# A change to a kernel

A Trainium2 kernel in Tile. Each change is traced through the code before it is run; then its result is given, and at the end why.

## The inputs

The reference program's inputs, by name, type and shape:

~~~text
L0_attn_x: float32 [4, 2048, 256]
L0_attn_in_proj_w: float32 [1024, 256]
L0_attn_conv_w: float32 [512, 1, 4]
L0_attn_conv_b: float32 [512]
L0_attn_x_proj_w: float32 [96, 512]
L0_attn_dt_proj_w: float32 [512, 64]
L0_attn_dt_proj_b: float32 [512]
L0_attn_A_log: float32 [512, 16]
L0_attn_out_proj_w: float32 [256, 512]
L0_ffn_Wg_DN: float32 [256, 8]
L0_ffn_Wl1_ND2H: float32 [8, 256, 1024]
L0_ffn_Wl2_NHD: float32 [8, 512, 256]
L0_c: float32 [4, 256]
L0_wmod: float32 [256, 1536]
~~~

## The kernel

This version passes the check below.

~~~python
from contextlib import ExitStack
import numpy as np
import concourse.bacc as bacc
import concourse.bass as bass
import concourse.tile as tile
from concourse import mybir
from concourse._compat import with_exitstack
from concourse.bass_utils import run_bass_kernel_spmd
F32 = mybir.dt.float32
I32 = mybir.dt.int32
AF = mybir.ActivationFunctionType
ALU = mybir.AluOpType
AX = mybir.AxisListType
P = 128
B, L, D = 4, 2048, 256
DI = 512
NS = 16
RK = 64
NE = 8
NR = NE - 1
H = 512
HC = H // P
T = 512
NT = T // P
NCH = L // T
KD = D // P
G = DI // P
NQ = 4
NJ = 4
EPS = 1e-5
@with_exitstack
def tile_block(ctx: ExitStack, tc: tile.TileContext, x, wi_t, conv_w, conv_b, xp_t, dt_t, a_log, wo_t,
               wg, w1, w2, c_t, wmod, out):
    nc = tc.nc
    mul, add, sub = ALU.mult, ALU.add, ALU.subtract
    NC = B * NCH
    groups = []
    for b in range(B):
        groups.append((b * NCH, NCH))
    GT = NCH * NT
    CAP = GT * P
    CAPP = CAP + P
    NTG = GT + NR - 1
    const = ctx.enter_context(tc.tile_pool(name="const", bufs=1))
    io = ctx.enter_context(tc.tile_pool(name="io", bufs=2))
    wk = ctx.enter_context(tc.tile_pool(name="wk", bufs=2))
    drm = ctx.enter_context(tc.tile_pool(name="drm", bufs=2, space=bass.MemoryType.DRAM))
    pmm = ctx.enter_context(tc.tile_pool(name="pmm", bufs=3, space=bass.MemoryType.PSUM))
    pda = ctx.enter_context(tc.tile_pool(name="pda", bufs=2, space=bass.MemoryType.PSUM))
    py = ctx.enter_context(tc.tile_pool(name="py", bufs=1, space=bass.MemoryType.PSUM))
    def mm_tile(name):
        return pmm.tile([P, 512], F32, tag="mm", name=name)
    ident = const.tile([P, P], F32, name="ident")
    nc.vector.memset(ident, 1.0)
    nc.gpsimd.affine_select(ident, ident, pattern=[[-1, P]], compare_op=ALU.is_equal, fill=0.0, base=0,
                            channel_multiplier=1)
    ones = const.tile([P, P], F32, name="ones")
    nc.vector.memset(ones, 1.0)
    tri = const.tile([P, P], F32, name="tri")
    nc.gpsimd.affine_select(tri, ones, pattern=[[1, P]], compare_op=ALU.is_gt, fill=0.0, base=0,
                            channel_multiplier=-1)
    ssum = const.tile([P, 32], F32, name="ssum")
    nc.vector.reduce_sum(ssum, ident.rearrange("p (n d) -> p d n", n=4), axis=AX.X)
    prio = const.tile([P, NR], F32, name="prio")
    ebase = const.tile([P, NR], F32, name="ebase")
    for i in range(NR):
        nc.vector.memset(prio[:, i : i + 1], float(NR - i))
        nc.vector.memset(ebase[:, i : i + 1], float(i * CAPP))
    tstep = const.tile([P, GT], F32, name="tstep")
    for i in range(GT):
        nc.vector.memset(tstep[:, i : i + 1], float(i * P))
    slot = const.tile([P, NTG], F32, name="slot")
    for i in range(NTG):
        nc.vector.memset(slot[:, i : i + 1], float(i))
    mhalf = const.tile([P, NT], F32, name="mhalf")
    nc.vector.memset(mhalf, -0.5)
    zero = const.tile([P, D], F32, name="zero")
    nc.vector.memset(zero, 0.0)
    a_sb = const.tile([P, G, NQ, NJ], F32, name="a_sb")
    nc.sync.dma_start(a_sb.rearrange("p g q j -> p (g q j)"), a_log)
    nc.scalar.activation(a_sb, a_sb, AF.Exp)
    nc.vector.tensor_scalar_mul(a_sb, a_sb, -1.0)
    cw = const.tile([P, G, 4], F32, name="cw")
    nc.sync.dma_start(cw, conv_w)
    cb = const.tile([P, G], F32, name="cb")
    nc.sync.dma_start(cb, conv_b)
    wi = const.tile([P, KD, 2 * DI], F32, name="wi")
    nc.sync.dma_start(wi, wi_t.rearrange("(k p) m -> p k m", p=P))
    xp = const.tile([P, G, 96], F32, name="xp")
    nc.sync.dma_start(xp, xp_t.rearrange("(g p) m -> p g m", p=P))
    nc.vector.tensor_scalar_mul(xp[:, :, 0:RK], xp[:, :, 0:RK], 0.5)
    nc.vector.tensor_scalar_mul(xp[:, :, RK : RK + NS], xp[:, :, RK : RK + NS], 0.25)
    nc.vector.tensor_scalar_mul(xp[:, :, RK + NS :], xp[:, :, RK + NS :], 0.5)
    dtw = const.tile([RK + 1, DI], F32, name="dtw")
    nc.sync.dma_start(dtw, dt_t)
    dts = const.tile([RK + 1, T], F32, name="dts")
    nc.vector.memset(dts[RK : RK + 1, :], 1.0)
    wgs = const.tile([P, KD, NE], F32, name="wgs")
    nc.sync.dma_start(wgs, wg.rearrange("(k p) n -> p k n", p=P))
    halo = const.tile([P, G, 3], F32, name="halo")
    hst = const.tile([P, G, NQ, NJ], F32, name="hst")
    wog = const.tile([P, G, D], F32, name="wog")
    cs = const.tile([P, KD, B], F32, name="cs")
    nc.sync.dma_start(cs, c_t.rearrange("(k p) b -> p k b", p=P))
    cth = const.tile([P, KD, B], F32, name="cth")
    nc.scalar.activation(cth, cs, AF.Tanh, scale=0.5)
    nc.vector.scalar_tensor_tensor(cth, cth, 1.0, cs, op0=add, op1=mul)
    nc.vector.tensor_scalar_mul(cth, cth, 0.5)
    modt = const.tile([P, 4, KD, B], F32, name="modt")
    gdr = drm.tile([2, B, D], F32, name="gdr", bufs=1)
    for mi, part in enumerate((0, 1, 3, 4)):
        wm = io.tile([P, 1024], F32, tag="xt", name=f"wm{part}").rearrange("p (k m) -> p k m", k=4)[:, 0:KD, :]
        nc.sync.dma_start(wm, wmod[:, part * D : (part + 1) * D].rearrange("(k p) m -> p k m", p=P))
        ps = mm_tile(f"psmod{part}")
        for h in range(KD):
            for k in range(KD):
                nc.tensor.matmul(ps[:, h * B : (h + 1) * B], wm[:, k, h * P : (h + 1) * P], cth[:, k, :],
                                 start=k == 0, stop=k == KD - 1)
        nc.vector.tensor_scalar_add(modt[:, mi].rearrange("p k b -> p (k b)"), ps[:, 0 : KD * B],
                                    1.0 if part in (1, 4) else 0.0)
    for gi, part in enumerate((2, 5)):
        wm = io.tile([P, 1024], F32, tag="xt", name=f"wm{part}").rearrange("p (k m) -> p k m", k=4)[:, 0:KD, :]
        nc.sync.dma_start(wm, wmod[:, part * D : (part + 1) * D].rearrange("(k p) m -> p k m", p=P))
        ps = mm_tile(f"psg{part}")[0:B, 0:D]
        for k in range(KD):
            nc.tensor.matmul(ps, cth[:, k, :], wm[:, k, :], start=k == 0, stop=k == KD - 1)
        gt = wk.tile([P, 512], F32, tag="th", name=f"gt{part}")[0:B, 0:D]
        nc.vector.tensor_scalar(gt, ps, 0.0, 2.0, op0=ALU.is_ge, op1=mul)
        gm = wk.tile([P, 512], F32, tag="q", name=f"gm{part}", bufs=3)[0:B, 0:D]
        nc.vector.tensor_copy(gm, ps)
        nc.vector.scalar_tensor_tensor(gm, gm, -1.0, gm, op0=mul, op1=ALU.max)
        nc.vector.tensor_scalar_max(gm, gm, 0.25)
        nc.vector.scalar_tensor_tensor(gm, gt, -1.0, gm, op0=add, op1=mul)
        nc.sync.dma_start(gdr[gi], gm)
    w1s = const.tile([P, KD, 2 * H], F32, name="w1s")
    w2s = const.tile([P, HC, D], F32, name="w2s")
    nc.sync.dma_start(w1s, w1[NR].rearrange("(k p) m -> p k m", p=P))
    nc.sync.dma_start(w2s, w2[NR].rearrange("(h p) d -> p h d", p=P))
    gb = {}
    def norm(xt, n, inplace):
        st6 = wk.tile([P, NT, 6], F32, tag="st6", name=f"st6{n}")
        mv = wk.tile([P, NT, 2], F32, tag="mv", name=f"mv{n}")
        rs = wk.tile([P, NT], F32, tag="rs", name=f"rs{n}")
        xh = xt if inplace else io.tile([P, NT, D], F32, tag="xt", name=f"xh{n}")
        for t in range(NT):
            nc.vector.bn_stats(st6[:, t, :], xt[:, t, :])
            nc.vector.bn_aggr(mv[:, t, :], st6[:, t, :])
        nc.vector.tensor_scalar_add(rs, mv[:, :, 1], EPS)
        nc.gpsimd.tensor_tensor(rs, rs, mhalf, op=ALU.pow)
        for t in range(NT):
            nc.vector.tensor_scalar(xh[:, t, :], xt[:, t, :], mv[:, t, 0:1], rs[:, t : t + 1], op0=sub, op1=mul)
        return xh
    def modulate(xh, which, b, n, tag):
        hf = wk.tile([P, KD, T], F32, tag=tag, name=f"hf{n}", bufs=1)
        for k in range(KD):
            pt = mm_tile(f"pt{n}_{k}")
            for t in range(NT):
                nc.tensor.transpose(pt[:, t * P : (t + 1) * P], xh[:, t, k * P : (k + 1) * P], ident)
            nc.scalar.activation(hf[:, k, :], pt, AF.Identity, scale=modt[:, which + 1, k, b : b + 1],
                                 bias=modt[:, which, k, b : b + 1])
        return hf
    def in_proj(ps, col, s):
        for k in range(KD):
            nc.tensor.matmul(ps, wi[:, k, col : col + P], s["h1"][:, k, :], start=k == 0, stop=k == KD - 1)
    def phase_a(c, s):
        b, ci = divmod(c, NCH)
        r0 = c * T
        def a_norm():
            if ci == 0:
                nc.vector.memset(halo, 0.0)
            xt = io.tile([P, NT, D], F32, tag="xt", name=f"xt{c}")
            nc.sync.dma_start(xt, x[r0 : r0 + T, :].rearrange("(t p) d -> p t d", p=P))
            s["h1"] = modulate(norm(xt, f"a{c}", True), 0, b, f"a{c}", "h1")
            s["u"] = wk.tile([P, G, T], F32, tag="u", name=f"u{c}", bufs=1)
            s["r2"] = wk.tile([P, G, T], F32, tag="r2", name=f"r2{c}", bufs=1)
        def a_conv(g):
            def f():
                ps = mm_tile(f"xs{c}_{g}")
                in_proj(ps, g * P, s)
                xs = wk.tile([P, T + 3], F32, tag="xs", name=f"xs_{c}_{g}", bufs=1)
                nc.gpsimd.tensor_copy(xs[:, 0:3], halo[:, g, :])
                nc.scalar.activation(xs[:, 3:], ps, AF.Copy)
                nc.gpsimd.tensor_copy(halo[:, g, :], xs[:, T:])
                xc = wk.tile([P, T], F32, tag="xc", name=f"xc{c}_{g}")
                nc.scalar.activation(xc, ps, AF.Identity, scale=cw[:, g, 3:4], bias=cb[:, g : g + 1])
                for k in (2, 1, 0):
                    nc.vector.scalar_tensor_tensor(xc, xs[:, k : k + T], cw[:, g, k : k + 1], xc, op0=mul, op1=add)
                th = wk.tile([P, T], F32, tag="tha", name=f"tha{c}_{g}", bufs=1)
                nc.scalar.activation(th, xc, AF.Tanh, scale=0.5)
                nc.vector.scalar_tensor_tensor(s["u"][:, g, :], th, 1.0, xc, op0=add, op1=mul)
            return f
        def a_res(g):
            def f():
                ps = mm_tile(f"res{c}_{g}")
                in_proj(ps, DI + g * P, s)
                th = wk.tile([P, T], F32, tag="tha", name=f"thr{c}_{g}", bufs=1)
                nc.scalar.activation(th, ps, AF.Tanh, scale=0.5)
                nc.vector.scalar_tensor_tensor(s["r2"][:, g, :], th, 1.0, ps, op0=add, op1=mul)
            return f
        def a_xproj():
            u = s["u"]
            ps = mm_tile(f"xp{c}")
            for g in range(G):
                nc.tensor.matmul(ps[0:96, :], xp[:, g, :], u[:, g, :], start=g == 0, stop=g == G - 1)
            nc.scalar.activation(dts[0:RK, :], ps[0:RK, :], AF.Copy)
            bc = wk.tile([P, T], F32, tag="xc", name=f"bc{c}")
            nc.scalar.activation(bc[RK:96, :], ps[RK:96, :], AF.Copy)
            bcd = drm.tile([2 * NS, T], F32, tag="bcd", name=f"bcd{c}")
            nc.sync.dma_start(bcd, bc[RK:96, :])
            for nm, o in (("br", 0), ("cr", NS)):
                t_ = wk.tile([P, NQ, T], F32, tag=nm, name=f"{nm}{c}", bufs=1)
                s[nm] = t_
                for n4 in range(4):
                    nc.sync.dma_start(
                        t_[n4 * 32 : (n4 + 1) * 32],
                        bcd[o : o + NS, :].rearrange("(q n) t -> n q t", n=4)[n4 : n4 + 1].to_broadcast([32, NQ, T]))
        def a_dt():
            u = s["u"]
            dd = drm.tile([DI, T], F32, tag="dd", name=f"dd{c}")
            du = drm.tile([DI, T], F32, tag="du", name=f"du{c}")
            dl = wk.tile([P, G, T], F32, tag="dl", name=f"dl{c}", bufs=1)
            ab = wk.tile([P, G, T], F32, tag="ab", name=f"ab{c}", bufs=1)
            for g in range(G):
                ps = mm_tile(f"dt{c}_{g}")
                nc.tensor.matmul(ps, dtw[:, g * P : (g + 1) * P], dts, start=True, stop=True)
                nc.scalar.activation(ab[:, g, :], ps, AF.Abs)
                nc.scalar.activation(dl[:, g, :], ps, AF.Relu)
            nc.scalar.activation(ab, ab, AF.Exp, scale=-1.0)
            nc.scalar.activation(ab, ab, AF.Ln, bias=1.0)
            nc.gpsimd.tensor_tensor(dl, dl, ab, op=add)
            nc.sync.dma_start(dd.rearrange("(g p) t -> p g t", p=P), dl)
            nc.gpsimd.tensor_tensor(u, dl, u, op=mul)
            nc.sync.dma_start(du.rearrange("(g p) t -> p g t", p=P), u)
            s["dd"], s["du"] = dd, du
        return ([(a_norm, 2)] + [(a_conv(g), 1) for g in range(G)] + [(a_xproj, 1), (a_dt, 2)]
                + [(a_res(g), 1) for g in range(G)])
    def phase_b(c, s):
        b, ci = divmod(c, NCH)
        def load(g, jp):
            for nm in ("dd", "du"):
                t_ = wk.tile([P, 2, T], F32, tag="r" + nm, name=f"r{nm}{c}_{g}_{jp}", bufs=3)
                r0 = g * P + jp * 64
                src = s[nm][r0 : r0 + 64, :].rearrange("(j d) t -> d j t", j=2)
                for n4 in range(4):
                    nc.sync.dma_start(t_[n4 * 32 : (n4 + 1) * 32], src)
                s["r" + nm, g, jp] = t_
        def unit(g, q):
            def f():
                if q == 0:
                    if g == 0:
                        s["yg"] = wk.tile([P, G, T], F32, tag="yg", name=f"yg{c}", bufs=1)
                        load(0, 0)
                        load(0, 1)
                    s["y"] = py.tile([P, T], F32, tag="y", name=f"y{c}_{g}")
                hts = []
                for jp in range(2):
                    rd, ru = s["rdd", g, jp], s["rdu", g, jp]
                    hs = wk.tile([P, 2, T], F32, tag="hs", name=f"hs{c}_{g}_{q}_{jp}", bufs=4)
                    nc.gpsimd.tensor_tensor(hs, ru, s["br"][:, q, None, :].to_broadcast([P, 2, T]), op=mul)
                    da = pda.tile([P, 2, T], F32, tag="da", name=f"da{c}_{g}_{q}_{jp}")
                    for jj in range(2):
                        j = jp * 2 + jj
                        nc.scalar.activation(da[:, jj, :], rd[:, jj, :], AF.Exp, scale=a_sb[:, g, q, j : j + 1])
                    for jj in range(2):
                        j = jp * 2 + jj
                        nc.vector.tensor_tensor_scan(da[:, jj, :], da[:, jj, :], hs[:, jj, :],
                                                     0.0 if ci == 0 else hst[:, g, q, j : j + 1], op0=mul, op1=add)
                    if ci + 1 < NCH:
                        nc.vector.tensor_copy(hst[:, g, q, jp * 2 : jp * 2 + 2], da[:, :, T - 1])
                    nc.vector.tensor_tensor(hs, da, s["cr"][:, q, None, :].to_broadcast([P, 2, T]), op=mul)
                    hts.append(hs)
                    if q == 3 and g + 1 < G:
                        load(g + 1, jp)
                for j in range(NJ):
                    nc.tensor.matmul(s["y"][32 * j : 32 * (j + 1), :], ssum, hts[j // 2][:, j % 2, :], start=q == 0,
                                     stop=q == NQ - 1, tile_position=(0, 32 * j))
            return f
        def gate(g):
            def f():
                nc.vector.tensor_tensor(s["yg"][:, g, :], s["y"], s["r2"][:, g, :], op=mul)
            return f
        st = []
        for g in range(G):
            st += [(unit(g, q), 1) for q in range(NQ)] + [(gate(g), 0.1)]
        return st
    def phase_c(c, s, gr):
        b, ci = divmod(c, NCH)
        gi = c - gr["c0"]
        def c_out():
            if ci == 0:
                ga = wk.tile([P, D], F32, tag="ga", name=f"ga{b}", bufs=1)
                nc.sync.dma_start(ga, gdr[0, b : b + 1, :].to_broadcast([P, D]))
                gb[b] = wk.tile([P, D], F32, tag="gb", name=f"gb{b}", bufs=2)
                nc.sync.dma_start(gb[b], gdr[1, b : b + 1, :].to_broadcast([P, D]))
                st = io.tile([P, G, D], F32, tag="xt", name=f"wo{c}")
                nc.sync.dma_start(st, wo_t.rearrange("(g p) d -> p g d", p=P))
                nc.gpsimd.tensor_tensor(st, st, ga[:, None, :].to_broadcast([P, G, D]), op=mul)
                nc.gpsimd.tensor_scalar(wog, st, 0.5, None, op0=mul)
            xr = io.tile([P, NT, D], F32, tag="xt", name=f"xr{c}")
            nc.sync.dma_start(xr, x[c * T : (c + 1) * T, :].rearrange("(t p) d -> p t d", p=P))
            for tp in range(NT // 2):
                ps = mm_tile(f"po{c}_{tp}").rearrange("p (t d) -> p t d", t=2)
                for t in range(2):
                    for g in range(G):
                        tt = tp * 2 + t
                        nc.tensor.matmul(ps[:, t, :], s["yg"][:, g, tt * P : (tt + 1) * P], wog[:, g, :],
                                         start=g == 0, stop=g == G - 1)
                nc.vector.tensor_tensor(xr[:, tp * 2 : tp * 2 + 2, :], ps, xr[:, tp * 2 : tp * 2 + 2, :], op=add)
            s["x1"] = xr
        def c_norm():
            xh = norm(s["x1"], f"c{c}", False)
            s["xh"] = xh
            s["h2"] = modulate(xh, 2, b, f"c{c}", "h2")
        def c_gate():
            if gi == 0:
                gr["sorted"] = drm.tile([NR * CAPP, D], F32, tag="srt", name=f"srt{c}")
                gr["ro"] = drm.tile([NTG * P, D], F32, tag="ro", name=f"ro{c}")
                gr["part"] = drm.tile([CAP, D], F32, tag="part", name=f"part{c}")
                gr["pos"] = wk.tile([P, GT], F32, tag="pos", name=f"pos{c}")
                gr["posi"] = wk.tile([P, GT], I32, tag="posi", name=f"posi{c}")
                gr["oh"] = wk.tile([P, GT, NR], F32, tag="oh", name=f"oh{c}")
                gr["g"] = wk.tile([P, GT], F32, tag="gw", name=f"gw{c}")
                gr["cnt"] = wk.tile([P, NR], F32, tag="cnt", name=f"cnt{c}")
                nc.vector.tensor_copy(gr["cnt"], ebase)
            ps = mm_tile(f"pg{c}")[:, 0 : NT * NE].rearrange("p (t n) -> p t n", t=NT)
            for t in range(NT):
                for k in range(KD):
                    nc.tensor.matmul(ps[:, t, :], s["h2"][:, k, t * P : (t + 1) * P], wgs[:, k, :], start=k == 0,
                                     stop=k == KD - 1)
            lg = ps[:, :, 0:NR]
            m = wk.tile([P, NT], F32, tag="m", name=f"m{c}", bufs=1)
            e = wk.tile([P, NT, NR], F32, tag="e", name=f"e{c}", bufs=1)
            v = gr["oh"][:, gi * NT : (gi + 1) * NT, :]
            gg = gr["g"][:, gi * NT : (gi + 1) * NT]
            bc = lambda t_: t_[:, :, None].to_broadcast([P, NT, NR])
            nc.vector.tensor_reduce(m, lg, axis=AX.X, op=ALU.max)
            nc.vector.tensor_tensor(e, lg, bc(m), op=sub)
            nc.scalar.activation(e, e, AF.Exp)
            nc.vector.tensor_reduce(m, e, axis=AX.X, op=ALU.max)
            nc.vector.tensor_tensor(v, e, bc(m), op=ALU.is_equal)
            nc.vector.tensor_tensor(v, v, prio[:, None, :].to_broadcast([P, NT, NR]), op=mul)
            nc.vector.tensor_reduce(m, v, axis=AX.X, op=ALU.max)
            nc.vector.tensor_tensor(v, v, bc(m), op=ALU.is_equal)
            nc.vector.tensor_tensor(e, e, v, op=mul)
            nc.vector.reduce_sum(m, e, axis=AX.X)
            nc.vector.reciprocal(gg, m)
            nc.vector.tensor_tensor(gg, gg, m, op=mul)
            pr = mm_tile(f"pr{c}")
            p4 = pr[:, 0 : NT * NR].rearrange("p (t n) -> p t n", t=NT)
            nc.tensor.matmul(p4, tri, v, start=True, stop=False)
            for j in range(NT - 1):
                nc.tensor.matmul(p4[:, j + 1 :, :], ones, v[:, j : j + 1, :].to_broadcast([P, NT - 1 - j, NR]),
                                 start=False, stop=j == NT - 2)
            tot = pr[:, NT * NR : (NT + 1) * NR]
            for j in range(NT):
                nc.tensor.matmul(tot, ones, v[:, j, :], start=j == 0, stop=j == NT - 1)
            nc.vector.tensor_tensor(e, p4, gr["cnt"][:, None, :].to_broadcast([P, NT, NR]), op=add)
            nc.vector.tensor_tensor(e, e, v, op=mul)
            nc.vector.reduce_sum(gr["pos"][:, gi * NT : (gi + 1) * NT], e, axis=AX.X)
            pos = gr["posi"][:, gi * NT : (gi + 1) * NT]
            nc.vector.tensor_copy(pos, gr["pos"][:, gi * NT : (gi + 1) * NT])
            nc.vector.tensor_tensor(gr["cnt"], tot, gr["cnt"], op=add)
            for t in range(NT):
                nc.gpsimd.indirect_dma_start(out=gr["sorted"], in_=s["xh"][:, t, :], in_offset=None,
                                             out_offset=bass.IndirectOffsetOnAxis(ap=pos[:, t : t + 1], axis=0))
        return [(c_out, 1), (c_norm, 1), (c_gate, 1)]
    def swiglu(xT, nt, wu, wd, n):
        f = HC // nt
        parts = []
        for pr in range(nt):
            zs = []
            for half in (1, 0):
                ps = mm_tile(f"z{n}_{pr}_{half}").rearrange("p (h t) -> p h t", h=f)
                for h in range(f):
                    col = half * H + (pr * f + h) * P
                    for k in range(KD):
                        nc.tensor.matmul(ps[:, h, :], wu[:, k, col : col + P], xT[:, k, :], start=k == 0,
                                         stop=k == KD - 1)
                zs.append(ps)
            zb, za = zs
            th = wk.tile([P, 512], F32, tag="th", name=f"th{n}_{pr}").rearrange("p (h t) -> p h t", h=f)
            nc.scalar.activation(th, zb, AF.Tanh, scale=0.5)
            q = wk.tile([P, 512], F32, tag="q", name=f"q{n}_{pr}", bufs=3).rearrange("p (h t) -> p h t", h=f)
            nc.vector.scalar_tensor_tensor(q, th, 1.0, zb, op0=add, op1=mul)
            nc.vector.scalar_tensor_tensor(q, q, 0.5, za, op0=mul, op1=mul)
            parts.append(q)
        po = mm_tile(f"po{n}").rearrange("p (t d) -> p t d", t=2)
        for t in range(nt):
            for hc in range(HC):
                q = parts[hc // f]
                nc.tensor.matmul(po[:, t, :], q[:, hc % f, t * P : (t + 1) * P], wd[:, hc, :], start=hc == 0,
                                 stop=hc == HC - 1)
        return po
    def phase_d(c, s, gr):
        b, ci = divmod(c, NCH)
        gi = c - gr["c0"]
        def half(hf):
            def f():
                po = swiglu(s["h2"][:, :, hf * 256 : hf * 256 + 256], 2, w1s, w2s, f"s{c}_{hf}")
                if hf == 0:
                    s["sh"] = wk.tile([P, NT, D], F32, tag="sh", name=f"sh{c}", bufs=1)
                sl = slice(hf * 2, hf * 2 + 2)
                nc.vector.tensor_tensor(s["sh"][:, sl, :], po, gb[b][:, None, :].to_broadcast([P, 2, D]), op=mul)
            return f
        def fin():
            nc.gpsimd.tensor_tensor(s["sh"], s["sh"], s["x1"], op=add)
            nc.sync.dma_start(gr["part"][gi * T : (gi + 1) * T, :].rearrange("(t p) d -> p t d", p=P), s["sh"])
            s.clear()
        return [(half(0), 1), (half(1), 1), (fin, 0.2)]
    def phase_e(gr):
        c0, n = gr["c0"], gr["n"]
        b = c0 // NCH
        ntg = n * NT + NR - 1
        def plan():
            cnt = gr["cnt"]
            crow = wk.tile([P, NR], I32, tag="crow", name=f"crow{c0}")
            nc.vector.tensor_copy(crow, cnt)
            for e in range(NR):
                r = nc.sync.value_load(crow[0:1, e : e + 1], min_val=e * CAPP, max_val=e * CAPP + CAP)
                nc.sync.dma_start(gr["sorted"][bass.ds(r, P), :], zero)
            ne = wk.tile([P, NR], F32, tag="ne", name=f"ne{c0}", bufs=1)
            nc.vector.tensor_tensor(ne, cnt, ebase, op=sub)
            cmp = wk.tile([P, NR, GT], F32, tag="cmp", name=f"cmp{c0}", bufs=1)
            nc.vector.tensor_tensor(cmp, ne[:, :, None].to_broadcast([P, NR, GT]),
                                    tstep[:, None, :].to_broadcast([P, NR, GT]), op=ALU.is_gt)
            nc.vector.reduce_sum(ne, cmp, axis=AX.X)
            ct = wk.tile([P, NR], F32, tag="ct", name=f"ct{c0}", bufs=1)
            nc.vector.tensor_copy(ct[:, 0:1], ne[:, 0:1])
            for e in range(1, NR):
                nc.vector.tensor_tensor(ct[:, e : e + 1], ct[:, e - 1 : e], ne[:, e : e + 1], op=add)
            off = wk.tile([P, NR], F32, tag="off", name=f"off{c0}", bufs=1)
            nc.vector.tensor_tensor(off, ct, ne, op=sub)
            nc.vector.scalar_tensor_tensor(off, off, float(P), ebase, op0=mul, op1=sub)
            go = wk.tile([P, GT, NR], F32, tag="go", name=f"go{c0}", bufs=1)
            nc.vector.tensor_tensor(go, gr["oh"], off[:, None, :].to_broadcast([P, GT, NR]), op=mul)
            gs = wk.tile([P, GT], F32, tag="gs", name=f"gs{c0}", bufs=1)
            nc.vector.reduce_sum(gs, go, axis=AX.X)
            nc.vector.tensor_tensor(gs, gs, gr["pos"], op=add)
            gr["gpos"] = wk.tile([P, GT], I32, tag="gpos", name=f"gpos{c0}")
            nc.vector.tensor_copy(gr["gpos"], gs)
            sl = wk.tile([P, NTG], F32, tag="sl", name=f"sl{c0}", bufs=1)
            nc.vector.tensor_scalar_add(ne[:, 0:1], ct[:, NR - 1 : NR], -1.0)
            nc.vector.tensor_scalar(sl, slot, ne[:, 0:1], None, op0=ALU.min)
            ge = wk.tile([P, NTG, NR], F32, tag="ge", name=f"ge{c0}", bufs=1)
            ctb = ct[:, None, :].to_broadcast([P, NTG, NR])
            nc.vector.tensor_tensor(ge, sl[:, :, None].to_broadcast([P, NTG, NR]), ctb, op=ALU.is_ge)
            ei = wk.tile([P, NTG], F32, tag="ei", name=f"ei{c0}", bufs=1)
            nc.vector.reduce_sum(ei, ge, axis=AX.X)
            nc.vector.tensor_tensor(ge, ge, ctb, op=mul)
            pv = wk.tile([P, NTG], F32, tag="pv", name=f"pv{c0}", bufs=1)
            nc.vector.tensor_reduce(pv, ge, axis=AX.X, op=ALU.max)
            nc.vector.tensor_tensor(pv, sl, pv, op=sub)
            nc.vector.tensor_scalar_mul(pv, pv, float(P))
            nc.vector.scalar_tensor_tensor(pv, ei, float(CAPP), pv, op0=mul, op1=add)
            gr["ei"] = wk.tile([P, NTG], I32, tag="eii", name=f"eii{c0}")
            gr["ri"] = wk.tile([P, NTG], I32, tag="rii", name=f"rii{c0}")
            nc.vector.tensor_copy(gr["ei"], ei)
            nc.vector.tensor_copy(gr["ri"], pv)
        def tile_(i):
            def f():
                nm = f"r{c0}_{i}"
                er = nc.sync.value_load(gr["ei"][0:1, i : i + 1], min_val=0, max_val=NR - 1)
                rr = nc.sync.value_load(gr["ri"][0:1, i : i + 1], min_val=0, max_val=NR * CAPP - P)
                wu = wk.tile([P, KD, 2 * H], F32, tag="wu", name=f"wu{nm}")
                wd = wk.tile([P, HC, D], F32, tag="wd", name=f"wd{nm}")
                nc.sync.dma_start(wu, w1[bass.ds(er, 1)].rearrange("e (k p) m -> p (e k) m", p=P))
                nc.sync.dma_start(wd, w2[bass.ds(er, 1)].rearrange("e (h p) d -> p (e h) d", p=P))
                xg = wk.tile([P, D], F32, tag="xg", name=f"xg{nm}")
                nc.sync.dma_start(xg, gr["sorted"][bass.ds(rr, P), :])
                pt = mm_tile(f"pt{nm}")[:, 0:256].rearrange("p (k t) -> p k t", k=KD)
                xT = wk.tile([P, KD, P], F32, tag="xT", name=f"xT{nm}")
                for k in range(KD):
                    nc.tensor.transpose(pt[:, k, :], xg[:, k * P : (k + 1) * P], ident)
                    nc.scalar.activation(xT[:, k, :], pt[:, k, :], AF.Identity, scale=modt[:, 3, k, b : b + 1],
                                         bias=modt[:, 2, k, b : b + 1])
                po = swiglu(xT, 1, wu, wd, nm)
                ro = wk.tile([P, D], F32, tag="ro", name=f"ro{nm}")
                nc.vector.tensor_tensor(ro, po[:, 0, :], gb[b], op=mul)
                nc.sync.dma_start(gr["ro"][i * P : (i + 1) * P, :], ro)
            return f
        return [(plan, 0.5)] + [(tile_(i), 1) for i in range(ntg)]
    def phase_f(gr):
        c0, n = gr["c0"], gr["n"]
        def comb(gi):
            def f():
                rt = io.tile([P, NT, D], F32, tag="xt", name=f"rt{c0}_{gi}")
                pa = wk.tile([P, NT, D], F32, tag="sh", name=f"pa{c0}_{gi}", bufs=1)
                nc.sync.dma_start(pa, gr["part"][gi * T : (gi + 1) * T, :].rearrange("(t p) d -> p t d", p=P))
                for t in range(NT):
                    tt = gi * NT + t
                    nc.gpsimd.indirect_dma_start(
                        out=rt[:, t, :], out_offset=None, in_=gr["ro"],
                        in_offset=bass.IndirectOffsetOnAxis(ap=gr["gpos"][:, tt : tt + 1], axis=0))
                for t in range(NT):
                    tt = gi * NT + t
                    nc.vector.scalar_tensor_tensor(rt[:, t, :], rt[:, t, :], gr["g"][:, tt : tt + 1], pa[:, t, :],
                                                   op0=mul, op1=add)
                r0 = (c0 + gi) * T
                nc.sync.dma_start(out[r0 : r0 + T, :].rearrange("(t p) d -> p t d", p=P), rt)
            return f
        return [(comb(gi), 1) for gi in range(n)]
    steps = []
    def put(st, t0, t1):
        tot = sum(w for _, w in st)
        done = 0.0
        for f, w in st:
            steps.append((t0 + (t1 - t0) * done / tot, len(steps), f))
            done += w
    for gi, (c0, n) in enumerate(groups):
        gr = dict(c0=c0, n=n)
        for c in range(c0, c0 + n):
            s = {}
            put(phase_a(c, s), c, c + 0.9)
            put(phase_b(c, s), c + 1, c + 2)
            put(phase_c(c, s, gr), c + 2, c + 2.3)
            put(phase_d(c, s, gr), c + 2.3, c + 3)
        ce = c0 + n
        span = groups[gi + 1][1] - 0.5 if gi + 1 < len(groups) else 1.0
        put(phase_e(gr), ce + 1.35, ce + 1.35 + span)
        put(phase_f(gr), ce + 1.4 + span, ce + 1.85 + span)
    for _, _, f in sorted(steps, key=lambda z: z[:2]):
        f()
NAMES = ("x", "wi_t", "conv_w", "conv_b", "xp_t", "dt_t", "a_log", "wo_t", "wg", "w1", "w2", "c_t", "wmod")
def kernel(L0_attn_x, L0_attn_in_proj_w, L0_attn_conv_w, L0_attn_conv_b, L0_attn_x_proj_w, L0_attn_dt_proj_w,
           L0_attn_dt_proj_b, L0_attn_A_log, L0_attn_out_proj_w, L0_ffn_Wg_DN, L0_ffn_Wl1_ND2H, L0_ffn_Wl2_NHD,
           L0_c, L0_wmod):
    n = np.asarray
    lay = (
        n(L0_attn_x).reshape(B * L, D),
        n(L0_attn_in_proj_w).T,
        n(L0_attn_conv_w).reshape(G, P, 4).transpose(1, 0, 2),
        n(L0_attn_conv_b).reshape(G, P).T,
        n(L0_attn_x_proj_w).T,
        np.concatenate([n(L0_attn_dt_proj_w).T, n(L0_attn_dt_proj_b)[None, :]], axis=0),
        n(L0_attn_A_log).reshape(G, NJ, 32, NQ, 4).transpose(4, 2, 0, 3, 1).reshape(P, G * NQ * NJ),
        n(L0_attn_out_proj_w).T,
        n(L0_ffn_Wg_DN),
        n(L0_ffn_Wl1_ND2H),
        n(L0_ffn_Wl2_NHD),
        n(L0_c).T,
        n(L0_wmod),
    )
    arrays = {f"in_{k}_dram": np.ascontiguousarray(v) for k, v in zip(NAMES, lay)}
    nc = bacc.Bacc("TRN2", target_bir_lowering=False, num_devices=1)
    aps = [nc.dram_tensor(k, v.shape, mybir.dt.from_np(v.dtype), kind="ExternalInput").ap() for k, v in arrays.items()]
    o = nc.dram_tensor("out_0_dram", (B * L, D), F32, kind="ExternalOutput").ap()
    with tile.TileContext(nc) as tc:
        tile_block(tc, *aps, o)
    r = run_bass_kernel_spmd(nc, [arrays], core_ids=[0])
    return r.results[0]["out_0_dram"].reshape(B, L, D)
~~~

## The check

Each version is built for the chip and then run in the instruction-level simulator with its race detector on. The run must end, and the outputs must be finite and agree with the reference within bounds. A version can fail by a data race, a semaphore race, a deadlock, NaN or inf, wrong values, a read of memory that it has not written, or a refusal by the build. The simulator fills memory that was never written with NaN and refuses most reads of bytes that still belong to an earlier tile. Tile gives a tile its slot at its first write; tiles of one tag take their slots in the order in which the code first writes them, while other ready work may be reordered; a deadlock over slots is found when the kernel is built.

## Change 1, to the kernel above

~~~diff
--- before.py
+++ after.py
@@ -28,25 +28,28 @@
 NQ = 4
 NJ = 4
 EPS = 1e-5
+MMB = 4
 @with_exitstack
 def tile_block(ctx: ExitStack, tc: tile.TileContext, x, wi_t, conv_w, conv_b, xp_t, dt_t, a_log, wo_t,
                wg, w1, w2, c_t, wmod, out):
     nc = tc.nc
     mul, add, sub = ALU.mult, ALU.add, ALU.subtract
-    NC = B * NCH
+    after = mybir.DependencyInfo(mybir.DependencyClass.NoSync, mybir.DependencyReason.SCHED_ONLY)
     groups = []
     for b in range(B):
-        groups.append((b * NCH, NCH))
+        parts = (NCH - 1, 1) if b == B - 1 else (NCH,)
+        for i, n in enumerate(parts):
+            groups.append((b * NCH + sum(parts[:i]), n))
     GT = NCH * NT
     CAP = GT * P
     CAPP = CAP + P
     NTG = GT + NR - 1
     const = ctx.enter_context(tc.tile_pool(name="const", bufs=1))
-    io = ctx.enter_context(tc.tile_pool(name="io", bufs=2))
+    io = ctx.enter_context(tc.tile_pool(name="io", bufs=4))
     wk = ctx.enter_context(tc.tile_pool(name="wk", bufs=2))
     drm = ctx.enter_context(tc.tile_pool(name="drm", bufs=2, space=bass.MemoryType.DRAM))
-    pmm = ctx.enter_context(tc.tile_pool(name="pmm", bufs=3, space=bass.MemoryType.PSUM))
-    pda = ctx.enter_context(tc.tile_pool(name="pda", bufs=2, space=bass.MemoryType.PSUM))
+    pmm = ctx.enter_context(tc.tile_pool(name="pmm", bufs=MMB, space=bass.MemoryType.PSUM))
+    pda = ctx.enter_context(tc.tile_pool(name="pda", bufs=7 - MMB, space=bass.MemoryType.PSUM))
     py = ctx.enter_context(tc.tile_pool(name="py", bufs=1, space=bass.MemoryType.PSUM))
     def mm_tile(name):
         return pmm.tile([P, 512], F32, tag="mm", name=name)
@@ -135,7 +138,6 @@
     w1s = const.tile([P, KD, 2 * H], F32, name="w1s")
     w2s = const.tile([P, HC, D], F32, name="w2s")
     nc.sync.dma_start(w1s, w1[NR].rearrange("(k p) m -> p k m", p=P))
-    nc.sync.dma_start(w2s, w2[NR].rearrange("(h p) d -> p h d", p=P))
     gb = {}
     def norm(xt, n, inplace):
         st6 = wk.tile([P, NT, 6], F32, tag="st6", name=f"st6{n}")
@@ -147,8 +149,10 @@
             nc.vector.bn_aggr(mv[:, t, :], st6[:, t, :])
         nc.vector.tensor_scalar_add(rs, mv[:, :, 1], EPS)
         nc.gpsimd.tensor_tensor(rs, rs, mhalf, op=ALU.pow)
+        nb = wk.tile([P, NT], F32, tag="nb", name=f"nb{n}")
+        nc.vector.scalar_tensor_tensor(nb, mv[:, :, 0], -1.0, rs, op0=mul, op1=mul)
         for t in range(NT):
-            nc.vector.tensor_scalar(xh[:, t, :], xt[:, t, :], mv[:, t, 0:1], rs[:, t : t + 1], op0=sub, op1=mul)
+            nc.scalar.activation(xh[:, t, :], xt[:, t, :], AF.Identity, scale=rs[:, t : t + 1], bias=nb[:, t : t + 1])
         return xh
     def modulate(xh, which, b, n, tag):
         hf = wk.tile([P, KD, T], F32, tag=tag, name=f"hf{n}", bufs=1)
@@ -172,7 +176,7 @@
             nc.sync.dma_start(xt, x[r0 : r0 + T, :].rearrange("(t p) d -> p t d", p=P))
             s["h1"] = modulate(norm(xt, f"a{c}", True), 0, b, f"a{c}", "h1")
             s["u"] = wk.tile([P, G, T], F32, tag="u", name=f"u{c}", bufs=1)
-            s["r2"] = wk.tile([P, G, T], F32, tag="r2", name=f"r2{c}", bufs=1)
+            s["r2"] = wk.tile([P, G, T], F32, tag="r2", name=f"r2{c}", bufs=2)
         def a_conv(g):
             def f():
                 ps = mm_tile(f"xs{c}_{g}")
@@ -207,30 +211,34 @@
             nc.scalar.activation(bc[RK:96, :], ps[RK:96, :], AF.Copy)
             bcd = drm.tile([2 * NS, T], F32, tag="bcd", name=f"bcd{c}")
             nc.sync.dma_start(bcd, bc[RK:96, :])
-            for nm, o in (("br", 0), ("cr", NS)):
-                t_ = wk.tile([P, NQ, T], F32, tag=nm, name=f"{nm}{c}", bufs=1)
-                s[nm] = t_
-                for n4 in range(4):
-                    nc.sync.dma_start(
-                        t_[n4 * 32 : (n4 + 1) * 32],
-                        bcd[o : o + NS, :].rearrange("(q n) t -> n q t", n=4)[n4 : n4 + 1].to_broadcast([32, NQ, T]))
+            for q in range(NQ):
+                for nm, o in (("br", 0), ("cr", NS)):
+                    t_ = wk.tile([P, T], F32, tag=f"{nm}{q}", name=f"{nm}{c}_{q}", bufs=1)
+                    s[nm, q] = t_
+                    for n4 in range(4):
+                        r = o + q * 4 + n4
+                        nc.sync.dma_start(t_[n4 * 32 : (n4 + 1) * 32], bcd[r : r + 1, :].to_broadcast([32, T]))
         def a_dt():
             u = s["u"]
             dd = drm.tile([DI, T], F32, tag="dd", name=f"dd{c}")
             du = drm.tile([DI, T], F32, tag="du", name=f"du{c}")
-            dl = wk.tile([P, G, T], F32, tag="dl", name=f"dl{c}", bufs=1)
-            ab = wk.tile([P, G, T], F32, tag="ab", name=f"ab{c}", bufs=1)
-            for g in range(G):
-                ps = mm_tile(f"dt{c}_{g}")
-                nc.tensor.matmul(ps, dtw[:, g * P : (g + 1) * P], dts, start=True, stop=True)
-                nc.scalar.activation(ab[:, g, :], ps, AF.Abs)
-                nc.scalar.activation(dl[:, g, :], ps, AF.Relu)
-            nc.scalar.activation(ab, ab, AF.Exp, scale=-1.0)
-            nc.scalar.activation(ab, ab, AF.Ln, bias=1.0)
-            nc.gpsimd.tensor_tensor(dl, dl, ab, op=add)
-            nc.sync.dma_start(dd.rearrange("(g p) t -> p g t", p=P), dl)
-            nc.gpsimd.tensor_tensor(u, dl, u, op=mul)
-            nc.sync.dma_start(du.rearrange("(g p) t -> p g t", p=P), u)
+            for gp in range(2):
+                dl = wk.tile([P, 2, T], F32, tag="dl", name=f"dl{c}_{gp}", bufs=1)
+                ab = wk.tile([P, 2, T], F32, tag="ab", name=f"ab{c}_{gp}", bufs=1)
+                for g2 in range(2):
+                    g = gp * 2 + g2
+                    ps = mm_tile(f"dt{c}_{g}")
+                    nc.tensor.matmul(ps, dtw[:, g * P : (g + 1) * P], dts, start=True, stop=True)
+                    nc.scalar.activation(ab[:, g2, :], ps, AF.Abs)
+                    nc.scalar.activation(dl[:, g2, :], ps, AF.Relu)
+                nc.scalar.activation(ab, ab, AF.Exp, scale=-1.0)
+                nc.scalar.activation(ab, ab, AF.Ln, bias=1.0)
+                nc.gpsimd.tensor_tensor(dl, dl, ab, op=add)
+                rows = slice(gp * 2 * P, (gp + 1) * 2 * P)
+                nc.sync.dma_start(dd[rows, :].rearrange("(g p) t -> p g t", p=P), dl)
+                ug = u[:, gp * 2 : gp * 2 + 2, :]
+                nc.gpsimd.tensor_tensor(ug, dl, ug, op=mul)
+                nc.sync.dma_start(du[rows, :].rearrange("(g p) t -> p g t", p=P), ug)
             s["dd"], s["du"] = dd, du
         return ([(a_norm, 2)] + [(a_conv(g), 1) for g in range(G)] + [(a_xproj, 1), (a_dt, 2)]
                 + [(a_res(g), 1) for g in range(G)])
@@ -248,7 +256,6 @@
             def f():
                 if q == 0:
                     if g == 0:
-                        s["yg"] = wk.tile([P, G, T], F32, tag="yg", name=f"yg{c}", bufs=1)
                         load(0, 0)
                         load(0, 1)
                     s["y"] = py.tile([P, T], F32, tag="y", name=f"y{c}_{g}")
@@ -256,28 +263,30 @@
                 for jp in range(2):
                     rd, ru = s["rdd", g, jp], s["rdu", g, jp]
                     hs = wk.tile([P, 2, T], F32, tag="hs", name=f"hs{c}_{g}_{q}_{jp}", bufs=4)
-                    nc.gpsimd.tensor_tensor(hs, ru, s["br"][:, q, None, :].to_broadcast([P, 2, T]), op=mul)
-                    da = pda.tile([P, 2, T], F32, tag="da", name=f"da{c}_{g}_{q}_{jp}")
+                    nc.gpsimd.tensor_tensor(hs, ru, s["br", q][:, None, :].to_broadcast([P, 2, T]), op=mul)
                     for jj in range(2):
                         j = jp * 2 + jj
-                        nc.scalar.activation(da[:, jj, :], rd[:, jj, :], AF.Exp, scale=a_sb[:, g, q, j : j + 1])
-                    for jj in range(2):
-                        j = jp * 2 + jj
-                        nc.vector.tensor_tensor_scan(da[:, jj, :], da[:, jj, :], hs[:, jj, :],
+                        da = pda.tile([P, T], F32, tag="da", name=f"da{c}_{g}_{q}_{j}")
+                        nc.scalar.activation(da, rd[:, jj, :], AF.Exp, scale=a_sb[:, g, q, j : j + 1])
+                        nc.vector.tensor_tensor_scan(da, da, hs[:, jj, :],
                                                      0.0 if ci == 0 else hst[:, g, q, j : j + 1], op0=mul, op1=add)
-                    if ci + 1 < NCH:
-                        nc.vector.tensor_copy(hst[:, g, q, jp * 2 : jp * 2 + 2], da[:, :, T - 1])
-                    nc.vector.tensor_tensor(hs, da, s["cr"][:, q, None, :].to_broadcast([P, 2, T]), op=mul)
+                        if ci + 1 < NCH:
+                            nc.scalar.activation(hst[:, g, q, j : j + 1], da[:, T - 1 : T], AF.Copy)
+                        nc.vector.tensor_tensor(hs[:, jj, :], da, s["cr", q], op=mul)
                     hts.append(hs)
                     if q == 3 and g + 1 < G:
                         load(g + 1, jp)
-                for j in range(NJ):
-                    nc.tensor.matmul(s["y"][32 * j : 32 * (j + 1), :], ssum, hts[j // 2][:, j % 2, :], start=q == 0,
-                                     stop=q == NQ - 1, tile_position=(0, 32 * j))
+                last = None
+                for j in (2, 3, 0, 1):
+                    m = nc.tensor.matmul(s["y"][32 * j : 32 * (j + 1), :], ssum, hts[j // 2][:, j % 2, :],
+                                         start=q == 0, stop=q == NQ - 1, tile_position=(0, 32 * j))
+                    if last is not None:
+                        tc.add_manual_dep(m.ins, last.ins.name, after, reason="column groups side by side")
+                    last = m
             return f
         def gate(g):
             def f():
-                nc.vector.tensor_tensor(s["yg"][:, g, :], s["y"], s["r2"][:, g, :], op=mul)
+                nc.vector.tensor_tensor(s["r2"][:, g, :], s["y"], s["r2"][:, g, :], op=mul)
             return f
         st = []
         for g in range(G):
@@ -296,6 +305,9 @@
                 nc.sync.dma_start(st, wo_t.rearrange("(g p) d -> p g d", p=P))
                 nc.gpsimd.tensor_tensor(st, st, ga[:, None, :].to_broadcast([P, G, D]), op=mul)
                 nc.gpsimd.tensor_scalar(wog, st, 0.5, None, op0=mul)
+                st = io.tile([P, HC, D], F32, tag="xt", name=f"w2s{c}")
+                nc.sync.dma_start(st, w2[NR].rearrange("(h p) d -> p h d", p=P))
+                nc.gpsimd.tensor_tensor(w2s, st, gb[b][:, None, :].to_broadcast([P, HC, D]), op=mul)
             xr = io.tile([P, NT, D], F32, tag="xt", name=f"xr{c}")
             nc.sync.dma_start(xr, x[c * T : (c + 1) * T, :].rearrange("(t p) d -> p t d", p=P))
             for tp in range(NT // 2):
@@ -303,7 +315,7 @@
                 for t in range(2):
                     for g in range(G):
                         tt = tp * 2 + t
-                        nc.tensor.matmul(ps[:, t, :], s["yg"][:, g, tt * P : (tt + 1) * P], wog[:, g, :],
+                        nc.tensor.matmul(ps[:, t, :], s["r2"][:, g, tt * P : (tt + 1) * P], wog[:, g, :],
                                          start=g == 0, stop=g == G - 1)
                 nc.vector.tensor_tensor(xr[:, tp * 2 : tp * 2 + 2, :], ps, xr[:, tp * 2 : tp * 2 + 2, :], op=add)
             s["x1"] = xr
@@ -364,18 +376,22 @@
                 nc.gpsimd.indirect_dma_start(out=gr["sorted"], in_=s["xh"][:, t, :], in_offset=None,
                                              out_offset=bass.IndirectOffsetOnAxis(ap=pos[:, t : t + 1], axis=0))
         return [(c_out, 1), (c_norm, 1), (c_gate, 1)]
-    def swiglu(xT, nt, wu, wd, n):
+    def swiglu_up(xT, nt, wu, n):
         f = HC // nt
         parts = []
         for pr in range(nt):
             zs = []
+            last = None
             for half in (1, 0):
                 ps = mm_tile(f"z{n}_{pr}_{half}").rearrange("p (h t) -> p h t", h=f)
                 for h in range(f):
                     col = half * H + (pr * f + h) * P
                     for k in range(KD):
-                        nc.tensor.matmul(ps[:, h, :], wu[:, k, col : col + P], xT[:, k, :], start=k == 0,
-                                         stop=k == KD - 1)
+                        m = nc.tensor.matmul(ps[:, h, :], wu[:, k, col : col + P], xT[:, k, :], start=k == 0,
+                                             stop=k == KD - 1)
+                        if last is not None:
+                            tc.add_manual_dep(m.ins, last.ins.name, after, reason="gate half first")
+                        last = m
                 zs.append(ps)
             zb, za = zs
             th = wk.tile([P, 512], F32, tag="th", name=f"th{n}_{pr}").rearrange("p (h t) -> p h t", h=f)
@@ -384,6 +400,9 @@
             nc.vector.scalar_tensor_tensor(q, th, 1.0, zb, op0=add, op1=mul)
             nc.vector.scalar_tensor_tensor(q, q, 0.5, za, op0=mul, op1=mul)
             parts.append(q)
+        return parts
+    def swiglu_down(parts, nt, wd, n):
+        f = HC // nt
         po = mm_tile(f"po{n}").rearrange("p (t d) -> p t d", t=2)
         for t in range(nt):
             for hc in range(HC):
@@ -396,14 +415,14 @@
         gi = c - gr["c0"]
         def half(hf):
             def f():
-                po = swiglu(s["h2"][:, :, hf * 256 : hf * 256 + 256], 2, w1s, w2s, f"s{c}_{hf}")
+                n = f"s{c}_{hf}"
+                po = swiglu_down(swiglu_up(s["h2"][:, :, hf * 256 : hf * 256 + 256], 2, w1s, n), 2, w2s, n)
                 if hf == 0:
                     s["sh"] = wk.tile([P, NT, D], F32, tag="sh", name=f"sh{c}", bufs=1)
                 sl = slice(hf * 2, hf * 2 + 2)
-                nc.vector.tensor_tensor(s["sh"][:, sl, :], po, gb[b][:, None, :].to_broadcast([P, 2, D]), op=mul)
+                nc.vector.tensor_tensor(s["sh"][:, sl, :], po, s["x1"][:, sl, :], op=add)
             return f
         def fin():
-            nc.gpsimd.tensor_tensor(s["sh"], s["sh"], s["x1"], op=add)
             nc.sync.dma_start(gr["part"][gi * T : (gi + 1) * T, :].rearrange("(t p) d -> p t d", p=P), s["sh"])
             s.clear()
         return [(half(0), 1), (half(1), 1), (fin, 0.2)]
@@ -456,29 +475,51 @@
             gr["ri"] = wk.tile([P, NTG], I32, tag="rii", name=f"rii{c0}")
             nc.vector.tensor_copy(gr["ei"], ei)
             nc.vector.tensor_copy(gr["ri"], pv)
-        def tile_(i):
+        def load(i):
+            nm = f"r{c0}_{i}"
+            er = nc.sync.value_load(gr["ei"][0:1, i : i + 1], min_val=0, max_val=NR - 1)
+            rr = nc.sync.value_load(gr["ri"][0:1, i : i + 1], min_val=0, max_val=NR * CAPP - P)
+            xg = wk.tile([P, D], F32, tag="xg", name=f"xg{nm}")
+            nc.sync.dma_start(xg, gr["sorted"][bass.ds(rr, P), :])
+            wu = wk.tile([P, KD, 2 * H], F32, tag="wu", name=f"wu{nm}")
+            nc.sync.dma_start(wu, w1[bass.ds(er, 1)].rearrange("e (k p) m -> p (e k) m", p=P))
+            wd = wk.tile([P, HC, D], F32, tag="wd", name=f"wd{nm}")
+            nc.sync.dma_start(wd, w2[bass.ds(er, 1)].rearrange("e (h p) d -> p (e h) d", p=P))
+            gr["w", i] = wu, wd, xg
+        def turn(i):
+            nm = f"r{c0}_{i}"
+            xg = gr["w", i][2]
+            pt = mm_tile(f"pt{nm}")[:, 0:256].rearrange("p (k t) -> p k t", k=KD)
+            xT = wk.tile([P, KD, P], F32, tag="xT", name=f"xT{nm}")
+            for k in range(KD):
+                nc.tensor.transpose(pt[:, k, :], xg[:, k * P : (k + 1) * P], ident)
+                nc.scalar.activation(xT[:, k, :], pt[:, k, :], AF.Identity, scale=modt[:, 3, k, b : b + 1],
+                                     bias=modt[:, 2, k, b : b + 1])
+            gr["xT", i] = xT
+        def first():
+            load(0)
+            turn(0)
+        def up(i):
+            def f():
+                if i + 1 < ntg:
+                    load(i + 1)
+                gr["q", i] = swiglu_up(gr["xT", i], 1, gr["w", i][0], f"r{c0}_{i}")
+                if i + 1 < ntg:
+                    turn(i + 1)
+            return f
+        def down(i):
             def f():
                 nm = f"r{c0}_{i}"
-                er = nc.sync.value_load(gr["ei"][0:1, i : i + 1], min_val=0, max_val=NR - 1)
-                rr = nc.sync.value_load(gr["ri"][0:1, i : i + 1], min_val=0, max_val=NR * CAPP - P)
-                wu = wk.tile([P, KD, 2 * H], F32, tag="wu", name=f"wu{nm}")
-                wd = wk.tile([P, HC, D], F32, tag="wd", name=f"wd{nm}")
-                nc.sync.dma_start(wu, w1[bass.ds(er, 1)].rearrange("e (k p) m -> p (e k) m", p=P))
-                nc.sync.dma_start(wd, w2[bass.ds(er, 1)].rearrange("e (h p) d -> p (e h) d", p=P))
-                xg = wk.tile([P, D], F32, tag="xg", name=f"xg{nm}")
-                nc.sync.dma_start(xg, gr["sorted"][bass.ds(rr, P), :])
-                pt = mm_tile(f"pt{nm}")[:, 0:256].rearrange("p (k t) -> p k t", k=KD)
-                xT = wk.tile([P, KD, P], F32, tag="xT", name=f"xT{nm}")
-                for k in range(KD):
-                    nc.tensor.transpose(pt[:, k, :], xg[:, k * P : (k + 1) * P], ident)
-                    nc.scalar.activation(xT[:, k, :], pt[:, k, :], AF.Identity, scale=modt[:, 3, k, b : b + 1],
-                                         bias=modt[:, 2, k, b : b + 1])
-                po = swiglu(xT, 1, wu, wd, nm)
+                po = swiglu_down(gr["q", i], 1, gr["w", i][1], nm)
                 ro = wk.tile([P, D], F32, tag="ro", name=f"ro{nm}")
                 nc.vector.tensor_tensor(ro, po[:, 0, :], gb[b], op=mul)
                 nc.sync.dma_start(gr["ro"][i * P : (i + 1) * P, :], ro)
-            return f
-        return [(plan, 0.5)] + [(tile_(i), 1) for i in range(ntg)]
+                del gr["w", i], gr["xT", i], gr["q", i]
+            return f
+        st = [(plan, 0.5), (first, 0.5)]
+        for i in range(ntg):
+            st += [(up(i), 1), (down(i), 0.5)]
+        return st
     def phase_f(gr):
         c0, n = gr["c0"], gr["n"]
         def comb(gi):
@@ -510,14 +551,14 @@
         gr = dict(c0=c0, n=n)
         for c in range(c0, c0 + n):
             s = {}
-            put(phase_a(c, s), c, c + 0.9)
+            put(phase_a(c, s), c - 0.35, c + 0.5)
             put(phase_b(c, s), c + 1, c + 2)
             put(phase_c(c, s, gr), c + 2, c + 2.3)
             put(phase_d(c, s, gr), c + 2.3, c + 3)
         ce = c0 + n
         span = groups[gi + 1][1] - 0.5 if gi + 1 < len(groups) else 1.0
-        put(phase_e(gr), ce + 1.35, ce + 1.35 + span)
-        put(phase_f(gr), ce + 1.4 + span, ce + 1.85 + span)
+        put(phase_e(gr), ce + 1.7, ce + 1.7 + span)
+        put(phase_f(gr), ce + 1.8 + span, ce + 1.85 + span)
     for _, _, f in sorted(steps, key=lambda z: z[:2]):
         f()
 NAMES = ("x", "wi_t", "conv_w", "conv_b", "xp_t", "dt_t", "a_log", "wo_t", "wg", "w1", "w2", "c_t", "wmod")
@@ -544,7 +585,7 @@
     nc = bacc.Bacc("TRN2", target_bir_lowering=False, num_devices=1)
     aps = [nc.dram_tensor(k, v.shape, mybir.dt.from_np(v.dtype), kind="ExternalInput").ap() for k, v in arrays.items()]
     o = nc.dram_tensor("out_0_dram", (B * L, D), F32, kind="ExternalOutput").ap()
-    with tile.TileContext(nc) as tc:
+    with tile.TileContext(nc, schedule_with_timeline_sim=True) as tc:
         tile_block(tc, *aps, o)
     r = run_bass_kernel_spmd(nc, [arrays], core_ids=[0])
     return r.results[0]["out_0_dram"].reshape(B, L, D)
~~~

### Trace

1. The hunks, in order.
   - `MMB = 4`; unused `NC` goes; `after` is a NoSync dependency; the last batch becomes two groups of (3, 1) chunks.
   - Pools: `io` 2→4; `pmm` 4 and `pda` 3 (tiles now [P, T]).
   - The constant load of `w2s` is removed; `c_out` writes it instead, scaled by `gb[b]`.
   - `norm`: a new tag `nb`; the apply moves to ScalarE.
   - `r2` takes two buffers and replaces `yg`.
   - `br`/`cr` become eight [P, T] tags; `a_dt` works in halves.
   - `phase_b` has one `da` per j, ScalarE saves `hst`, and the y matmuls are chained 2, 3, 0, 1.
   - `swiglu` splits into up and down, with ordered z matmuls; `phase_d` adds `x1` directly.
   - `phase_e` becomes load, turn, up and down. Times of phases a, e and f shift; the scheduling option changes.

2. PSUM. `pmm` has 4 × 2 KiB, `pda` 3 × 2 KiB, `py` 1 × 2 KiB: 8 banks, exactly full. The scan writes fp32 to PSUM with one PSUM tensor input (`da`), `hs` in SBUF. The product has `da` in PSUM and `cr` in SBUF. No GpSimd operand is in PSUM. Closed.

3. SBUF. `io` gains 8192 B, `r2` 8192, `yg` loses 8192, `dl` and `ab` lose 4096 each, and `br`/`cr` stay at 16384. Only `nb` is added, 64 B with padding. In total: const 34080, io 16384, wk about 159104, so 209568 B against about 208 KiB usable. It fits.

4. `norm`. `nb` = (mean × -1) × rs, and `AF.Identity` with scale `rs` and bias `nb` gives (x - mean)·rs. The Trainium skill's ScalarE page gives `func(scale * in + bias)` with [P,1] operands. `nb` is written before the activation reads it. Values hold.

5. `br`/`cr`. The old pattern `(q n)` with n=4 reads row q*4+n4; the new `r = o + q * 4 + n4` names the same rows: q=0, n4=0 is 0; q=2, n4=1 is 9; q=3, n4=3 for cr is 31. Can one buffer hang? `a_xproj` of chunk c+1 stands at c+1.04, while `phase_b(c)` reads until c+2. The remaining units need `rdd`, `hs`, `da`, `y` and `r2`, none of which waits on the new `br`. Closed.

6. `a_dt`: gp=0 covers rows 0–255, gp=1 rows 256–511, with u groups 0–1 and 2–3. `a_xproj` has read all of `u` before. Correct.

7. `r2`: `a_res(c+2)` begins at c+2.24 and `c_out(c)` reads at c+2.0, so two slots serve. The gate writes in place, each element from its own position.

8. The y matmuls write quadrants 2, 3, 0, 1 of one bank with `start` at q=0. The PSUM page of the Trainium skill limits the clear to the written quadrants, so a start on one does not touch another. The chains run on one engine, each later instruction naming an earlier one, so no cycle.

9. `w2s`: for batch b+1 it is rewritten at c+2.0, after every half of the previous batch is traced; Tile orders that overwrite. po already carries the gate, so `po + x1` equals the old result. `gb[2]` at 10.0 follows the last use of `gb[0]` before 9.2.

10. Tag `sh` (one slot). For group 0 the combs stand at 9.3–9.34 and `half(0)`, `half(1)`, `fin` of chunk 7 at 9.3, 9.62, 9.94. Can `pa` hold up `half(1)`? `pa` waits for the release after `fin`; `half(1)` needs mm, th, q, `x1` and `h2`, none queued behind `pa`. The four `rt` tiles wait as well, and `half(1)` needs no new `xt` slot. No cycle.

11. `phase_e` pipelining. `up(0)` loads 1 (slots 0 and 1 of `wu` taken), `up(1)` loads 2 after `down(0)` has used `wd` 0 and `up(0)` has used `wu` 0. `xT` 0 is finished by `up(0)` before `turn(2)`. For the last i, `load` and `turn` are skipped. `q` holds one from `up` and two from a half: 3 slots. Closed.

12. The group split. `groups` becomes (0,4), (4,4), (8,4), (12,3), (15,1). Tiles are still sized by `GT` = 16:
`gr["oh"] = wk.tile([P, GT, NR], ...)`, `gr["pos"] = wk.tile([P, GT], ...)`.
Writers: `v = gr["oh"][:, gi * NT : (gi + 1) * NT, :]` and `reduce_sum(gr["pos"][:, gi * NT : (gi + 1) * NT], ...)`. With n=4, gi=0..3 covers columns 0–15. With c0=12, n=3, gi=0..2 covers 0–11. With c0=15, n=1, only 0–3.

13. Who reads columns 12–15 of group 12? In `plan`:
`nc.vector.tensor_tensor(go, gr["oh"], off[:, None, :].to_broadcast([P, GT, NR]), op=mul)` reads all 16. Then `nc.vector.tensor_tensor(gs, gs, gr["pos"], op=add)` reads all 16 positions. Is there a memset of either? The group setup at `gi == 0` writes only `cnt`. The diff leaves `plan`'s reads at full `GT`.

14. What lies in those bytes? `oh` has two buffers, and group 12 is the fourth `oh` tile, so its slot was used before by an earlier, full group. Columns 12–15 of the new tile were not written under it: bytes 12·7·4 = 336 to 448 still belong to an earlier tile. The simulator refuses such a read. `phase_f` indexes only tt < n·NT, so the values would never be used, but the instruction still reads them. No schedule avoids it: `plan` of group 12 is always traced and nothing writes these columns under the new tile.

15. Remaining places. `ntg` = 3·4+6 = 18 and 4+6 = 10 bound the row tiles, and `slot` is full. These hold.

16. Weighing. Steps 2–11 leave no fault in PSUM, slots or values. Step 14 is certain on every schedule: the read of `gr["oh"]` in `plan` for c0=12, with `gr["pos"]` just after it, touches columns never written under that tile. The forecast is a refused read of stale or unwritten memory.

Verdict before the run: it reads memory that it has not written, or goes out of bounds (chance of passing: 4 in 100).

### Result

The version read memory that it had not written, or went out of bounds.

~~~text
RuntimeError: Attempt to read data for sbuf tensor oh12_16023 (id: 1887) accessed memory that's potentially conflicting with
  - oh4_5564 (line 333, id: 685)
~~~

## Trying a fix

Step 14 found this: `oh12_16023` (id 1887) is read whole, and its columns 12–15 still lie over `oh4_5564` (line 333, id 685), from the `(NCH - 1, 1)` split. `plan` must stop at `n * NT` columns, also for `pos`; the gather's view of `ro` likewise.

~~~diff
--- before.py
+++ after.py
@@ -431,4 +431,5 @@
         b = c0 // NCH
         ntg = n * NT + NR - 1
+        gt = n * NT
         def plan():
             cnt = gr["cnt"]
@@ -451,10 +452,10 @@
             nc.vector.tensor_tensor(off, ct, ne, op=sub)
             nc.vector.scalar_tensor_tensor(off, off, float(P), ebase, op0=mul, op1=sub)
-            go = wk.tile([P, GT, NR], F32, tag="go", name=f"go{c0}", bufs=1)
-            nc.vector.tensor_tensor(go, gr["oh"], off[:, None, :].to_broadcast([P, GT, NR]), op=mul)
-            gs = wk.tile([P, GT], F32, tag="gs", name=f"gs{c0}", bufs=1)
+            go = wk.tile([P, gt, NR], F32, tag="go", name=f"go{c0}", bufs=1)
+            nc.vector.tensor_tensor(go, gr["oh"][:, 0:gt, :], off[:, None, :].to_broadcast([P, gt, NR]), op=mul)
+            gs = wk.tile([P, gt], F32, tag="gs", name=f"gs{c0}", bufs=1)
             nc.vector.reduce_sum(gs, go, axis=AX.X)
-            nc.vector.tensor_tensor(gs, gs, gr["pos"], op=add)
-            gr["gpos"] = wk.tile([P, GT], I32, tag="gpos", name=f"gpos{c0}")
+            nc.vector.tensor_tensor(gs, gs, gr["pos"][:, 0:gt], op=add)
+            gr["gpos"] = wk.tile([P, gt], I32, tag="gpos", name=f"gpos{c0}")
             nc.vector.tensor_copy(gr["gpos"], gs)
             sl = wk.tile([P, NTG], F32, tag="sl", name=f"sl{c0}", bufs=1)
@@ -531,5 +532,5 @@
                     tt = gi * NT + t
                     nc.gpsimd.indirect_dma_start(
-                        out=rt[:, t, :], out_offset=None, in_=gr["ro"],
+                        out=rt[:, t, :], out_offset=None, in_=gr["ro"][0 : (n * NT + NR - 1) * P, :],
                         in_offset=bass.IndirectOffsetOnAxis(ap=gr["gpos"][:, tt : tt + 1], axis=0))
                 for t in range(NT):
~~~

Groups 12 and 15 now read 12 and 4 columns, exactly those their chunks write, and `phase_f` indexes no others. `go`, `gs` and `gpos` only shrink within their tags, so space does not grow. The gather sees 18 and 10 row tiles, which hold every computed position. The sliced gather source is a small new risk, and groups 12 and 15 have not yet run past `plan`, so a later fault may show; a pass is likely. Chance of passing: 86 in 100.

The patched version passed the check.

The run bears out the cause: with the reads cut to `n * NT` columns, the refusal is gone. The patch cures it and adds no order; it gives up neither the (3, 1) split nor any overlap. The hunks on `pos` and on the gather's view of `ro` were not run alone, so neither is proven needed, and the patched version was not run on a chip. The allocation of `ro` still has the full `NTG * P` rows, which is harmless.

## Why change 1 failed

The rule, a refused read of bytes that still belong to an earlier tile, comes from the stated check. In the kernel before the change every group had n=4, so 4·4 = 16 columns were all written.

By the code only the checker objects: sums run within a column, and `comb` uses only `tt` below n·NT, so the surplus `gpos` columns are never used. The patch therefore removes a read that no output depends on. This is inferred from the code and was not tried on a chip.

The trace in hindsight. The forecast was right; steps 12 to 14 decided it.

Step 10 is false in "The four `rt` tiles wait as well", and, for `comb(0)`, in "`pa` waits for the release after `fin`". `comb(0)` and `half(0)` of chunk 7 tie at 9.3, and group 0's steps were put earlier, so `comb(0)` comes first: three combs wait behind chunk 7's `fin`. The finding of no cycle stands, and the patched version's pass agrees with it.

Step 15's "These hold" passes over `gr["ro"]`: 22·128 = 2816 rows are allocated, group 12 writes 18·128 = 2304, and the gather named the whole tile. The patched version slices the gather's source to the written rows. Whether the checker would have objected to the whole tile was not tested.

To carry over. When a change makes some groups smaller, list every tile still sized for the full group and compare the columns each smaller group writes with those that whole-tile reads touch, even where the surplus results are never used.
